# A change to a kernel

A Trainium2 kernel in Tile for eight cores. Each change is traced through the code before it is run; then its result is given, and at the end why.

## The inputs

From the reference program:

~~~python
kernel_name = 'mk_xattn_seq_d1_seqx_r2_4e2fd5'
_drawn_inputs = setup_float32
def setup_float32(seed: int=0):
    np.random.seed(seed)
    _w = jnp.asarray
    def _rec_inputs():
        import jax
        import jax.numpy as jnp
        _rk = jax.random.key(0)
        x = 7.22e-05 + 1 * jax.random.normal(jax.random.fold_in(_rk, 1), (32, 512, 512), jnp.float32)
        _lenS = 512 - jax.random.randint(jax.random.fold_in(_rk, 7), (32,), 0, max(1, 512 // 4) + 1, jnp.int32)
        _lenS2 = 512 - jax.random.randint(jax.random.fold_in(_rk, 8), (32,), 0, max(1, 512 // 4) + 1, jnp.int32)
        _ctx_1024P = jax.random.normal(jax.random.fold_in(_rk, 11), (32, 16, 512), jnp.float32)
        _ctx_1024c = jax.random.dirichlet(jax.random.fold_in(_rk, 511), 0.3 * jnp.ones((16,), jnp.float32), (32, 512))
        _ctx_1024t = jnp.einsum('bsk,bkd->bsd', _ctx_1024c, _ctx_1024P)
        _ctx_1024t = _ctx_1024t * jax.lax.rsqrt(jnp.mean(jnp.square(_ctx_1024t)) + 1e-12) * 0.953939
        ctx_1024 = 4.13588e-05 + 0.999923 * (_ctx_1024t + 0.3 * jax.random.normal(jax.random.fold_in(_rk, 611), (32, 512, 512), jnp.float32))
        return (x, ctx_1024)
    x, ctx_1024 = _rec_inputs()
    def _L0_xattn_setup():
        import jax, jax.numpy as jnp
        import numpy as np
        NH = 16
        key = jax.random.key(0)
        ks = jax.random.split(key, 5)
        B, N, D = (4, 1024, 512)
        return {'tgt': jax.random.normal(ks[0], (B, N, D), dtype=jnp.float32), 'memory': jax.random.normal(ks[1], (B, N, D), dtype=jnp.float32), 'Wq': jax.random.normal(ks[2], (D, D), dtype=jnp.float32) * (1.0 / np.sqrt(D)), 'Wk': jax.random.normal(ks[3], (D, D), dtype=jnp.float32) * (1.0 / np.sqrt(D)), 'Wv': jax.random.normal(ks[4], (D, D), dtype=jnp.float32) * (1.0 / np.sqrt(D))}
    _L0_xattn_all = _L0_xattn_setup()
    _L0_xattn_in = {k: v for k, v in _L0_xattn_all.items() if k in ('Wq', 'Wk', 'Wv')}
    del _L0_xattn_all
    return {'x': x, 'ctx_1024': ctx_1024, 'L0_xattn_Wq': _L0_xattn_in['Wq'], 'L0_xattn_Wk': _L0_xattn_in['Wk'], 'L0_xattn_Wv': _L0_xattn_in['Wv']}
def setup_float32(seed=0):
    import zlib
    import numpy as np
    out = dict(_drawn_inputs(seed))
    spreads = {}
    factors = {}
    for name, (base, spread) in spreads.items():
        noise = np.random.default_rng([zlib.crc32(name.encode()), seed]).standard_normal(out[name].shape)
        drawn = base * np.exp(spread * noise) if base else spread * noise
        out[name] = jnp.asarray(drawn.astype(out[name].dtype))
    for name, factor in factors.items():
        out[name] = (out[name] * factor).astype(out[name].dtype)
    return out
def setup_inputs():
    return {k: jnp.asarray(v).astype(jnp.bfloat16) for k, v in setup_float32(0).items()}
~~~

## The kernel

This version passes the check below.

~~~python
import math
from concourse import bass, mybir
from concourse.libnrt import (
    PhysicalAddress,
    get_dma_mask_from_physical,
    logical_to_physical_core_id,
)
from concourse.masks import make_identity
BF = mybir.dt.bfloat16
F32 = mybir.dt.float32
ACTF = mybir.ActivationFunctionType
ALU = mybir.AluOpType
AX = mybir.AxisListType
P = 128
D = 512
NT = 8
ROWS = 64
SCALE = 1.0 / math.sqrt(32.0)
GROUPS = ((1, 2), (4, 6), (2, 4), (6, 8))
STAGES = ((0,), (1, 2), (3, 4), (5, 6), (7,))
NS = len(STAGES)
NG = len(GROUPS)
NSEM_DST = 4 + NG * (NS - 1)
NX = 4
LATE = (NS - 2, NS - 1)
def input_shard_spec():
    shard = (("core_a", "core_b", "hbm"), None)
    return {"L0_xattn_Wq": shard, "L0_xattn_Wk": shard, "L0_xattn_Wv": shard}
def kernel(tc, ins, outs):
    nc = tc.nc
    x, ctx = ins["x"], ins["ctx_1024"]
    wq, wk, wv = ins["L0_xattn_Wq"], ins["L0_xattn_Wk"], ins["L0_xattn_Wv"]
    out = outs[0]
    with (
        tc.tile_pool(name="sb", bufs=1) as sb,
        tc.tile_pool(name="work", bufs=2) as work,
        tc.tile_pool(name="ps_tp", bufs=3, space=bass.MemoryType.PSUM) as ps_tp,
        tc.tile_pool(name="ps_s", bufs=2, space=bass.MemoryType.PSUM) as ps_s,
        tc.tile_pool(name="ps_k", bufs=1, space=bass.MemoryType.PSUM) as ps_k,
        tc.tile_pool(name="ps_sm", bufs=2, space=bass.MemoryType.PSUM) as ps_sm,
    ):
        ident = sb.tile([P, P], BF, name="ident")
        zeros = sb.tile([P, D], BF, name="zeros")
        wq3 = sb.tile([32, 2, D], BF, name="wq3")
        wk3 = sb.tile([32, 2, D], BF, name="wk3")
        wv3 = sb.tile([32, 2, D], BF, name="wv3")
        ctxs = sb.tile([P, 4, D], BF, name="ctxs")
        x0s = sb.tile([P, 4, D], BF, name="x0s")
        wkT = sb.tile([P, 4, 64], BF, name="wkT")
        wqT = sb.tile([P, 4, 64], BF, name="wqT")
        wvT = sb.tile([P, 4, 64], BF, name="wvT")
        ctxT = [sb.tile([P, 4, P], BF, name=f"ctxT{kb}") for kb in range(4)]
        kTa = sb.tile([64, 3, P], BF, name="kTa")
        kTb = sb.tile([64, P], BF, name="kTb")
        qbd = [sb.tile([64, 2, ROWS], BF, name=f"qbd{t}") for t in range(NT)]
        hmask = sb.tile([64, 2], F32, name="hmask")
        vaug = sb.tile([P, 4, 65], BF, name="vaug")
        warm = sb.tile([P, 1], F32, name="warm")
        xa = sb.tile([P, D], BF, name="xa")
        xe = sb.tile([P, NX, D], BF, name="xe")
        dst_r1 = sb.tile([P, D], BF, name="dst_r1")
        dst_e1 = [sb.tile([P, NX // 2, D], BF, name=f"dst_e1_{i}") for i in range(2)]
        dst_far = sb.tile([P, 6, D], BF, name="dst_far")
        xs, dst = [None], [None]
        att_all = [sb.tile([ROWS if s == NS - 1 else P, 8, 64], BF, name=f"att_all{s}") for s in range(NS)]
        for s in range(1, NS):
            rows = ROWS * len(STAGES[s])
            xs.append(sb.tile([rows, 8 if s in LATE else 4, D], BF, name=f"xs{s}"))
            dst.append([
                sb.tile([rows, hi - (0 if s in LATE and g == 0 else lo), 4 * D], BF, name=f"dst{s}_{g}")
                for g, (lo, hi) in enumerate(GROUPS)
            ])
        shared = [a[:] for a in att_all] + [d[:] for per in dst[1:] for d in per]
        shared += [dst_r1[:], dst_e1[0][:], dst_e1[1][:], dst_far[:]]
        with (
            tc.manual_schedule(),
            tc.collective(
                replica_groups=[list(range(8))], shared_outs=shared, sems=NS + NSEM_DST + 1
            ) as cc,
        ):
            sem_att = cc.sems[:NS]
            sem_r1, sem_e1a, sem_e1b, sem_far = cc.sems[NS : NS + 4]
            sem_dst = [None] + [cc.sems[NS + 4 + NG * s : NS + 4 + NG * (s + 1)] for s in range(NS - 1)]
            sem_loc = cc.sems[NS + NSEM_DST]
            loc = {"bc": 0, "src": []}
            for kb in range(4):
                nc.sync.dma_start(out=ctxs[:, kb], in_=ctx[0, kb * P : (kb + 1) * P])
            nc.sync.dma_start(out=x0s[:, 0], in_=x[0, 0:P])
            for w3, w in ((wk3, wk), (wq3, wq), (wv3, wv)):
                nc.sync.dma_start(out=w3[:], in_=w[:, :].rearrange("(a p) d -> p a d", p=32))
            nc.sync.dma_start(out=x0s[:, 1:4], in_=x[0, P:512].rearrange("(a p) d -> p a d", p=P))
            make_identity(nc, ident[:])
            nc.vector.memset(zeros[:], 0.0)
            nc.vector.memset(warm[:], 0.0)
            nc.scalar.activation(warm[:], warm[:], ACTF.Exp)
            nc.vector.memset(vaug[:, :, 64:65], 1.0)
            nc.vector.memset(hmask[:], 0.0)
            nc.vector.memset(hmask[0:32, 0:1], SCALE)
            nc.vector.memset(hmask[32:64, 1:2], SCALE)
            for s in LATE:
                nc.gpsimd.memset(xs[s][:], 0.0)
            pid = nc.sync.partition_id()
            pid_p = nc.gpsimd.partition_id()
            def load(s):
                r0 = ROWS * STAGES[s][0]
                nc.sync.dma_start(out=xs[s][:], in_=x[bass.ds(4 * pid, 4), r0 : r0 + P].rearrange("b p d -> p b d"))
            load(1)
            nc.sync.dma_start(out=xa[:], in_=x[bass.ds(2 * pid, 2), 0:ROWS])
            for d in range(2):
                nc.sync.dma_start(
                    out=xe[64 * d : 64 * d + 64],
                    in_=x[bass.ds(16 + 8 * (pid & 1) + NX * d, NX), 0:ROWS].rearrange("b p d -> p b d"),
                )
            load(2)
            def load_late(s):
                r0 = ROWS * STAGES[s][0]
                rows = ROWS * len(STAGES[s])
                nc.vector.memset(xs[s][:, 0, 0:1], 0.0)
                nc.vector.memset(xs[s][:, 4, 0:1], 0.0)
                nc.sync.dma_start(
                    out=xs[s][:, 4:8], cond=(pid != 0),
                    in_=x[bass.ds(4 * pid, 4), r0 : r0 + rows].rearrange("b p d -> p b d"),
                )
                nc.sync.dma_start(
                    out=xs[s][:, 0:4], cond=(pid == 1),
                    in_=x[0:4, r0 : r0 + rows].rearrange("b p d -> p b d"),
                )
            def dummies(n):
                ps = ps_s.tile([P, D], F32, name="s", tag="s")
                for _ in range(n):
                    nc.tensor.matmul(ps[:], lhsT=zeros[:, 0:P], rhs=zeros[:], start=True, stop=True)
            def w_tr(src, dst_, copy):
                ps = ps_tp.tile([P, 4, P], BF, name="tps", tag="tps")
                for a in range(2):
                    for c in range(4):
                        nc.tensor.transpose(
                            ps[:, c, 32 * a : 32 * a + 32], src[:, a, c * P : (c + 1) * P], ident[0:32, 0:32]
                        )
                copy(dst_[:], ps[:, :, 0:64])
            def tr(src):
                ps = ps_tp.tile([P, 4, P], BF, name="tps", tag="tps")
                for c in range(4):
                    nc.tensor.transpose(ps[:, c], src[:, c * P : (c + 1) * P], ident[:])
                return ps
            def x_tr(qb, copy):
                ps = tr(x0s[:, qb])
                x0T = work.tile([P, 4, P], BF, name="x0T", tag="x0T")
                copy(x0T[:], ps[:])
                return x0T
            def q_proj(qb, x0T):
                ps = ps_sm.tile([P, 4, 64], F32, name="qps", tag="sm")
                q = ps[0:64, 0:2]
                for c in range(4):
                    nc.tensor.matmul(q, lhsT=wqT[:, c], rhs=x0T[:, c], start=(c == 0), stop=(c == 3))
                def split(i):
                    nc.vector.tensor_mul(
                        qbd[2 * qb + i][:],
                        ps[0:64, i : i + 1].to_broadcast([64, 2, ROWS]),
                        hmask[:].unsqueeze(2).to_broadcast([64, 2, ROWS]),
                    )
                return (lambda: split(0)), (lambda: split(1))
            def k_proj(ps, kb):
                for c in range(4):
                    nc.tensor.matmul(ps, lhsT=wkT[:, c], rhs=ctxT[kb][:, c], start=(c == 0), stop=(c == 3))
            def softmax(s):
                nm = work.tile([P, 1], F32, name="nm", tag="nm")
                nc.vector.tensor_reduce(nm[:], s[:], axis=AX.X, op=ALU.max, negate=True)
                p = work.tile([P, D], BF, name="p", tag="p")
                nc.scalar.activation(p[:], s[:], ACTF.Exp, bias=nm[:], scale=1.0)
                return p
            def scores(t):
                s = ps_s.tile([P, D], F32, name="s", tag="s")
                q = qbd[t][:].rearrange("p h q -> p (h q)")
                nc.tensor.matmul(s[:, 0 : 3 * P], lhsT=q, rhs=kTa[:].rearrange("p a b -> p (a b)"), start=True, stop=True)
                nc.tensor.matmul(s[:, 3 * P : 4 * P], lhsT=q, rhs=kTb[:], start=True, stop=True)
                return s
            def p_tr(p, copy):
                ps = ps_tp.tile([P, 4, P], BF, name="tps", tag="tps")
                for kc in range(4):
                    nc.tensor.transpose(ps[:, kc], p[:, kc * P : (kc + 1) * P], ident[:])
                pt = work.tile([P, 4, P], BF, name="pt", tag="pt")
                copy(pt[:], ps[:])
                return pt
            def pv_mm(pt):
                pv = ps_sm.tile([P, 4, 64], F32, name="pv", tag="sm")
                pv = pv[:].rearrange("p a b -> p (a b)")
                for kc in range(4):
                    nc.tensor.matmul(pv[:, 0:65], lhsT=pt[:, kc], rhs=vaug[:, kc], start=(kc == 0), stop=(kc == 3))
                return pv
            def norm(s, slot, pv):
                att = sb.tile([P, 64], BF, name=f"att{s}_{slot}")
                rec = work.tile([P, 1], F32, name="rec", tag="rec")
                nc.vector.reciprocal(rec[:], pv[:, 64:65])
                nc.vector.tensor_scalar_mul(att[:], pv[:, 0:64], rec[:, 0:1])
                return att
            def bcast(s, slot, att):
                inc = 0
                for h in range(2):
                    for d in range(2) if s == 0 else (slot,):
                        inc += cc.remote_dma_broadcast_einops(
                            att_all[s][64 * d : 64 * d + 64, :, 32 * h : 32 * h + 32],
                            att[64 * h : 64 * h + 64, 32 * h : 32 * h + 32],
                            remote_sem=sem_att[s], repeat="R p f -> S p R f", local_sem=sem_loc,
                        )
                        loc["bc"] += nc.gpsimd.remote_dma_broadcast_local_sem_inc
                loc["src"].append(att[:])
                return inc
            def acquire_att(s, inc):
                cc.wait_inc(sem_att[s], inc, acquire=[att_all[s][:]])
            def add_to(s, t):
                a = att_all[s][:].rearrange("p r f -> p (r f)")
                if len(t.shape) == 3:
                    a = a.unsqueeze(1).to_broadcast([t.shape[0], t.shape[1], D])
                nc.vector.tensor_add(t, t, a)
            def add(s):
                for j in range(0, xs[s].shape[1], 2):
                    add_to(s, xs[s][:, j : j + 2])
            def switch(body):
                for arm in tc.SwitchCoreId([mybir.EngineType.Pool], n=128):
                    lg = arm.logical
                    r = lg % 8
                    phys = lambda q: logical_to_physical_core_id(
                        lg - r + q, arm.node_id_4, trn_type="TRN2"
                    )
                    mask = lambda q: get_dma_mask_from_physical(phys(q), phys(0))
                    count = lambda lo, hi: sum(bin(mask(q)).count("1") for q in range(lo, hi))
                    def put(dst_, src, sem):
                        pa = PhysicalAddress.from_phys(phys(0))
                        cc.remote_dma(
                            dst_, src, remote_sem=sem, local_sem=sem_loc,
                            pid=pa.pnc, routing_id=pa.rid, dma_engine_mask=mask(r),
                        )
                    body(r, count, put)
            def send0(r, count, put):
                if r == 0:
                    cc.wait_inc(sem_r1, count(1, 2), acquire=[dst_r1[:]])
                    cc.wait_inc(sem_far, count(2, 8), acquire=[dst_far[:]])
                elif r == 1:
                    put(dst_r1[:], xa[:], sem_r1)
                else:
                    put(dst_far[:, r - 2], xa[:], sem_far)
            def send0e(i):
                sem = (sem_e1a, sem_e1b)[i]
                def body(r, count, put):
                    if r == 0:
                        cc.wait_inc(sem, count(1, 2), acquire=[dst_e1[i][:]])
                    elif r == 1:
                        put(
                            dst_e1[i][:].rearrange("p j d -> p (j d)"),
                            xe[:, 2 * i : 2 * i + 2].rearrange("p j d -> p (j d)"), sem,
                        )
                return body
            def send(s, last=False):
                def body(r, count, put):
                    if r == 0:
                        for g, (lo, hi) in enumerate(GROUPS):
                            cc.wait_inc(sem_dst[s][g], count(lo, hi), acquire=[dst[s][g][:]])
                    else:
                        g = [i for i, (lo, hi) in enumerate(GROUPS) if lo <= r < hi][0]
                        src = xs[s][:] if s not in LATE or r == 1 else xs[s][:, 4:8]
                        to = dst[s][g][:] if s in LATE and r == 1 else dst[s][g][:, r - GROUPS[g][0]]
                        if s in LATE and r == 1:
                            to = to.rearrange("p r f -> p (r f)")
                        put(to, src.rearrange("p j d -> p (j d)"), sem_dst[s][g])
                    if last:
                        n_local, srcs = loc["bc"], list(loc["src"])
                        if r:
                            n_local += count(r, r + 1) * (NS + 2 * (r == 1))
                            srcs += [xa[:]] + [t[:] for t in xs[1:]] + ([xe[:]] if r == 1 else [])
                        cc.wait_inc(sem_loc, n_local, acquire_for_writing=srcs, block_collective=True)
                switch(body)
            def put_out(dst_, src, pool=False):
                if pool:
                    nc.gpsimd.dma_start(out=dst_, in_=src, cond=(pid_p == 0))
                else:
                    nc.sync.dma_start(out=dst_, in_=src, cond=(pid == 0))
            def store(s, g):
                r0 = ROWS * STAGES[s][0]
                rows = ROWS * len(STAGES[s])
                lo, hi = (0, 1) if g < 0 else GROUPS[g]
                if s in LATE and g == 0:
                    lo = 0
                src = xs[s][:] if g < 0 else dst[s][g][:].rearrange("p r (j d) -> p (r j) d", j=4)
                put_out(out[4 * lo : 4 * hi, r0 : r0 + rows].rearrange("b p d -> p b d"), src)
            def store_xe(j, pool=False):
                put_out(out[16 + j : 24 : NX, 0:ROWS], xe[:, j], pool)
            def store_e1(j, pool=False):
                put_out(out[24 + j : 32 : NX, 0:ROWS], dst_e1[j // 2][:, j % 2], pool)
            def store0_far(d):
                put_out(out[4 + d : 16 : 2, 0:ROWS].rearrange("b p d -> p b d"), dst_far[64 * d : 64 * d + 64])
            V, A = nc.vector.tensor_copy, nc.scalar.copy
            dummies(4)
            for kb in range(4):
                V(ctxT[kb][:], tr(ctxs[:, kb])[:])
            x0T = x_tr(0, V)
            w_tr(wk3, wkT, A)
            w_tr(wq3, wqT, V)
            kpa = ps_k.tile([64, 3, P], F32, name="kpa")
            kpb = ps_sm.tile([P, 4, 64], F32, name="kpb", tag="sm")
            kpb = kpb[0:64, 0:2]
            k_proj(kpa[:, 0], 0)
            k_proj(kpa[:, 1], 1)
            q0, q1 = q_proj(0, x0T)
            k_proj(kpa[:, 2], 2)
            k_proj(kpb, 3)
            q0()
            A(kTa[:], kpa[:])
            V(kTb[:].rearrange("p (a b) -> p a b", a=2), kpb)
            w_tr(wv3, wvT, A)
            probs = {}
            sc0 = scores(0)
            q1()
            sc1 = scores(1)
            probs[0] = softmax(sc0)
            probs[1] = softmax(sc1)
            vps = ps_sm.tile([P, 4, 64], F32, name="vps", tag="sm")
            for kb in range(4):
                for c in range(4):
                    nc.tensor.matmul(
                        vps[:, kb], lhsT=ctxT[kb][:, c], rhs=wvT[:, c], start=(c == 0), stop=(c == 3)
                    )
            A(vaug[:, :, 0:64], vps[:])
            x0T = x_tr(1, V)
            pt0 = p_tr(probs.pop(0), V)
            q2, q3 = q_proj(1, x0T)
            q2()
            pv0 = pv_mm(pt0)
            pt1 = p_tr(probs.pop(1), A)
            sc2 = scores(2)
            acquire_att(0, bcast(0, 0, norm(0, 0, pv0)))
            q3()
            probs[2] = softmax(sc2)
            pv1 = pv_mm(pt1)
            add_to(0, xa[:])
            switch(send0)
            put_out(out[0:2, 0:ROWS], xa[:], True)
            for j in range(2):
                add_to(0, xe[:, j])
            store_xe(0, True)
            store_xe(1)
            switch(send0e(0))
            add_to(0, xe[:, 2:4])
            att1 = norm(1, 0, pv1)
            pv2 = pv_mm(p_tr(probs.pop(2), A))
            att2 = norm(1, 1, pv2)
            store_xe(2, True)
            acquire_att(1, bcast(1, 0, att1) + bcast(1, 1, att2))
            store_xe(3)
            switch(send0e(1))
            put_out(out[2:4, 0:ROWS], dst_r1[:])
            add(1)
            send(1)
            store_e1(0, True)
            store_e1(1)
            store_e1(2, True)
            store_e1(3)
            for d in range(2):
                store0_far(d)
            store(1, -1)
            store(1, 0)
            load_late(3)
            def prepare(qb):
                for f in q_proj(qb, x_tr(qb, A)):
                    f()
            def attend(s):
                inc = 0
                for t in STAGES[s]:
                    if t not in probs:
                        probs[t] = softmax(scores(t))
                for slot, t in enumerate(STAGES[s]):
                    inc += bcast(s, slot, norm(s, slot, pv_mm(p_tr(probs.pop(t), A))))
                acquire_att(s, inc)
            prepare(2)
            attend(2)
            prepare(3)
            attend(3)
            attend(4)
            load_late(4)
            add(2)
            send(2)
            store(1, 1)
            store(2, -1)
            store(2, 0)
            store(1, 2)
            store(1, 3)
            store(2, 1)
            add(3)
            send(3)
            store(3, 0)
            store(2, 2)
            store(2, 3)
            store(3, 1)
            add(4)
            send(4, True)
            store(4, 0)
            store(3, 2)
            store(3, 3)
            store(4, 1)
            store(4, 2)
            store(4, 3)
~~~

## The check

Each version is built for the chip and then run in the instruction-level simulator with its race detector on. The run must end, and the outputs must be finite and agree with the reference within bounds. A version can fail by a data race, a semaphore race, a deadlock, NaN or inf, wrong values, a read of memory that it has not written, or a refusal by the build. The simulator fills memory that was never written with NaN and refuses most reads of bytes that still belong to an earlier tile. Tile gives a tile its slot at its first write; tiles of one tag take their slots in the order in which the code first writes them, while other ready work may be reordered; a deadlock over slots is found when the kernel is built. The race detector takes semaphore waits and drains, with what follows from them, as order. Queue order serves between TensorE's matmuls and transposes, except in the row-tile case below; on another engine it does not order a compute instruction's write after an earlier compute instruction's read, whatever the distance. It also counts as data races, when nothing orders them, two engines on one PSUM bank and 32-partition quadrant, reads included; two matmuls from different row tiles of one tiling mode into one bank and quadrant; and two Pool instructions in which different Q7 cores both read or both write the same 16 partitions, the cores being counted from each operand's start partition. A wait on an engine's compute instruction covers its earlier compute instructions. Most reads of SBUF or PSUM bytes last written under another tensor's name are refused, padding included.

## Change 1, to the kernel above

~~~diff
--- before.py
+++ after.py
@@ -50,11 +50,10 @@
         wqT = sb.tile([P, 4, 64], BF, name="wqT")
         wvT = sb.tile([P, 4, 64], BF, name="wvT")
         ctxT = [sb.tile([P, 4, P], BF, name=f"ctxT{kb}") for kb in range(4)]
-        kTa = sb.tile([64, 3, P], BF, name="kTa")
-        kTb = sb.tile([64, P], BF, name="kTb")
+        kT = [sb.tile([64, n, P], BF, name=f"kT{i}") for i, n in enumerate((2, 1, 1))]
         qbd = [sb.tile([64, 2, ROWS], BF, name=f"qbd{t}") for t in range(NT)]
         hmask = sb.tile([64, 2], F32, name="hmask")
-        vaug = sb.tile([P, 4, 65], BF, name="vaug")
+        vs = sb.tile([P, 4, 64], BF, name="vs")
         warm = sb.tile([P, 1], F32, name="warm")
         xa = sb.tile([P, D], BF, name="xa")
         xe = sb.tile([P, NX, D], BF, name="xe")
@@ -93,7 +92,6 @@
             nc.vector.memset(zeros[:], 0.0)
             nc.vector.memset(warm[:], 0.0)
             nc.scalar.activation(warm[:], warm[:], ACTF.Exp)
-            nc.vector.memset(vaug[:, :, 64:65], 1.0)
             nc.vector.memset(hmask[:], 0.0)
             nc.vector.memset(hmask[0:32, 0:1], SCALE)
             nc.vector.memset(hmask[32:64, 1:2], SCALE)
@@ -147,6 +145,23 @@
                 x0T = work.tile([P, 4, P], BF, name="x0T", tag="x0T")
                 copy(x0T[:], ps[:])
                 return x0T
+            def x_tr_half(i, copy):
+                ps = ps_tp.tile([P, 4, P], BF, name="tps", tag="tps")
+                half = slice(64 * i, 64 * i + 64)
+                for c in range(4):
+                    nc.tensor.transpose(ps[:, c, 0:64], x0s[half, 0, c * P : (c + 1) * P], ident[half, half])
+                x0T = sb.tile([P, 4, ROWS], BF, name=f"x0Th{i}")
+                copy(x0T[:], ps[:, :, 0:64])
+                return x0T
+            def q_half(t, x0T):
+                ps = ps_sm.tile([P, 4, 64], F32, name="qps", tag="sm")
+                for c in range(4):
+                    nc.tensor.matmul(ps[0:64, 0], lhsT=wqT[:, c], rhs=x0T[:, c], start=(c == 0), stop=(c == 3))
+                nc.vector.tensor_mul(
+                    qbd[t][:],
+                    ps[0:64, 0:1].to_broadcast([64, 2, ROWS]),
+                    hmask[:].unsqueeze(2).to_broadcast([64, 2, ROWS]),
+                )
             def q_proj(qb, x0T):
                 ps = ps_sm.tile([P, 4, 64], F32, name="qps", tag="sm")
                 q = ps[0:64, 0:2]
@@ -162,36 +177,44 @@
             def k_proj(ps, kb):
                 for c in range(4):
                     nc.tensor.matmul(ps, lhsT=wkT[:, c], rhs=ctxT[kb][:, c], start=(c == 0), stop=(c == 3))
-            def softmax(s):
+            def softmax(t, s):
                 nm = work.tile([P, 1], F32, name="nm", tag="nm")
                 nc.vector.tensor_reduce(nm[:], s[:], axis=AX.X, op=ALU.max, negate=True)
                 p = work.tile([P, D], BF, name="p", tag="p")
-                nc.scalar.activation(p[:], s[:], ACTF.Exp, bias=nm[:], scale=1.0)
-                return p
+                den = work.tile([P, 1], F32, name="den", tag="den")
+                nc.scalar.activation(p[:], s[:], ACTF.Exp, bias=nm[:], scale=1.0, accum_out=den[:])
+                probs[t] = p, den
             def scores(t):
                 s = ps_s.tile([P, D], F32, name="s", tag="s")
                 q = qbd[t][:].rearrange("p h q -> p (h q)")
-                nc.tensor.matmul(s[:, 0 : 3 * P], lhsT=q, rhs=kTa[:].rearrange("p a b -> p (a b)"), start=True, stop=True)
-                nc.tensor.matmul(s[:, 3 * P : 4 * P], lhsT=q, rhs=kTb[:], start=True, stop=True)
+                k0 = 0
+                for k in kT:
+                    n = k.shape[1] * P
+                    nc.tensor.matmul(
+                        s[:, k0 : k0 + n], lhsT=q, rhs=k[:].rearrange("p a b -> p (a b)"), start=True, stop=True
+                    )
+                    k0 += n
                 return s
-            def p_tr(p, copy):
+            def p_tr(t, copy):
+                p, den = probs.pop(t)
                 ps = ps_tp.tile([P, 4, P], BF, name="tps", tag="tps")
                 for kc in range(4):
                     nc.tensor.transpose(ps[:, kc], p[:, kc * P : (kc + 1) * P], ident[:])
                 pt = work.tile([P, 4, P], BF, name="pt", tag="pt")
                 copy(pt[:], ps[:])
-                return pt
-            def pv_mm(pt):
+                rec = work.tile([P, 1], F32, name="rec", tag="rec", bufs=3)
+                nc.vector.reciprocal(rec[:], den[:])
+                return pt, rec
+            def pv_mm(pt_rec):
+                pt, rec = pt_rec
                 pv = ps_sm.tile([P, 4, 64], F32, name="pv", tag="sm")
-                pv = pv[:].rearrange("p a b -> p (a b)")
                 for kc in range(4):
-                    nc.tensor.matmul(pv[:, 0:65], lhsT=pt[:, kc], rhs=vaug[:, kc], start=(kc == 0), stop=(kc == 3))
-                return pv
-            def norm(s, slot, pv):
+                    nc.tensor.matmul(pv[:, 0], lhsT=pt[:, kc], rhs=vs[:, kc], start=(kc == 0), stop=(kc == 3))
+                return pv, rec
+            def norm(s, slot, pv_rec):
+                pv, rec = pv_rec
                 att = sb.tile([P, 64], BF, name=f"att{s}_{slot}")
-                rec = work.tile([P, 1], F32, name="rec", tag="rec")
-                nc.vector.reciprocal(rec[:], pv[:, 64:65])
-                nc.vector.tensor_scalar_mul(att[:], pv[:, 0:64], rec[:, 0:1])
+                nc.vector.tensor_scalar_mul(att[:], pv[:, 0], rec[:, 0:1])
                 return att
             def bcast(s, slot, att):
                 inc = 0
@@ -289,64 +312,73 @@
             def store0_far(d):
                 put_out(out[4 + d : 16 : 2, 0:ROWS].rearrange("b p d -> p b d"), dst_far[64 * d : 64 * d + 64])
             V, A = nc.vector.tensor_copy, nc.scalar.copy
+            probs = {}
             dummies(4)
             for kb in range(4):
                 V(ctxT[kb][:], tr(ctxs[:, kb])[:])
-            x0T = x_tr(0, V)
             w_tr(wk3, wkT, A)
+            x0T = x_tr_half(0, V)
             w_tr(wq3, wqT, V)
-            kpa = ps_k.tile([64, 3, P], F32, name="kpa")
-            kpb = ps_sm.tile([P, 4, 64], F32, name="kpb", tag="sm")
-            kpb = kpb[0:64, 0:2]
-            k_proj(kpa[:, 0], 0)
-            k_proj(kpa[:, 1], 1)
-            q0, q1 = q_proj(0, x0T)
-            k_proj(kpa[:, 2], 2)
-            k_proj(kpb, 3)
-            q0()
-            A(kTa[:], kpa[:])
-            V(kTb[:].rearrange("p (a b) -> p a b", a=2), kpb)
+            kp0 = ps_k.tile([64, 2, P], F32, name="kp0")
+            kp1 = ps_s.tile([P, D], F32, name="s", tag="s")
+            kp2 = ps_sm.tile([P, 4, 64], F32, name="kp2", tag="sm")
+            kp2 = kp2[0:64, 0:2]
+            k_proj(kp0[:, 0], 0)
+            k_proj(kp0[:, 1], 1)
+            A(kT[0][:], kp0[:])
+            q_half(0, x0T)
+            k_proj(kp1[0:64, 0:P], 2)
+            A(kT[1][:, 0], kp1[0:64, 0:P])
+            k_proj(kp2, 3)
+            V(kT[2][:, 0].rearrange("p (a b) -> p a b", a=2), kp2)
             w_tr(wv3, wvT, A)
-            probs = {}
             sc0 = scores(0)
-            q1()
-            sc1 = scores(1)
-            probs[0] = softmax(sc0)
-            probs[1] = softmax(sc1)
+            softmax(0, sc0)
+            x0T = x_tr_half(1, V)
             vps = ps_sm.tile([P, 4, 64], F32, name="vps", tag="sm")
             for kb in range(4):
                 for c in range(4):
                     nc.tensor.matmul(
                         vps[:, kb], lhsT=ctxT[kb][:, c], rhs=wvT[:, c], start=(c == 0), stop=(c == 3)
                     )
-            A(vaug[:, :, 0:64], vps[:])
-            x0T = x_tr(1, V)
-            pt0 = p_tr(probs.pop(0), V)
+            q_half(1, x0T)
+            sc1 = scores(1)
+            pt0 = p_tr(0, V)
+            A(vs[:], vps[:])
+            x0T = x_tr(1, A)
+            pv0 = pv_mm(pt0)
             q2, q3 = q_proj(1, x0T)
+            acquire_att(0, bcast(0, 0, norm(0, 0, pv0)))
+            softmax(1, sc1)
             q2()
-            pv0 = pv_mm(pt0)
-            pt1 = p_tr(probs.pop(1), A)
             sc2 = scores(2)
-            acquire_att(0, bcast(0, 0, norm(0, 0, pv0)))
-            q3()
-            probs[2] = softmax(sc2)
-            pv1 = pv_mm(pt1)
             add_to(0, xa[:])
             switch(send0)
-            put_out(out[0:2, 0:ROWS], xa[:], True)
+            put_out(out[0:2, 0:ROWS], xa[:])
+            softmax(2, sc2)
             for j in range(2):
                 add_to(0, xe[:, j])
             store_xe(0, True)
             store_xe(1)
             switch(send0e(0))
+            q3()
             add_to(0, xe[:, 2:4])
-            att1 = norm(1, 0, pv1)
-            pv2 = pv_mm(p_tr(probs.pop(2), A))
-            att2 = norm(1, 1, pv2)
+            att1 = norm(1, 0, pv_mm(p_tr(1, A)))
+            att2 = norm(1, 1, pv_mm(p_tr(2, A)))
             store_xe(2, True)
             acquire_att(1, bcast(1, 0, att1) + bcast(1, 1, att2))
             store_xe(3)
             switch(send0e(1))
+            x2 = x_tr(2, A)
+            q4, q5 = q_proj(2, x2)
+            q4()
+            q5()
+            sc3 = scores(3)
+            softmax(3, sc3)
+            x3 = x_tr(3, A)
+            q6, q7 = q_proj(3, x3)
+            q6()
+            q7()
             put_out(out[2:4, 0:ROWS], dst_r1[:])
             add(1)
             send(1)
@@ -359,23 +391,13 @@
             store(1, -1)
             store(1, 0)
             load_late(3)
-            def prepare(qb):
-                for f in q_proj(qb, x_tr(qb, A)):
-                    f()
-            def attend(s):
+            for s in range(2, NS):
                 inc = 0
-                for t in STAGES[s]:
-                    if t not in probs:
-                        probs[t] = softmax(scores(t))
                 for slot, t in enumerate(STAGES[s]):
-                    inc += bcast(s, slot, norm(s, slot, pv_mm(p_tr(probs.pop(t), A))))
+                    if t + 1 < NT:
+                        softmax(t + 1, scores(t + 1))
+                    inc += bcast(s, slot, norm(s, slot, pv_mm(p_tr(t, A))))
                 acquire_att(s, inc)
-            prepare(2)
-            attend(2)
-            prepare(3)
-            attend(3)
-            attend(4)
-            load_late(4)
             add(2)
             send(2)
             store(1, 1)
@@ -384,10 +406,11 @@
             store(1, 2)
             store(1, 3)
             store(2, 1)
+            load_late(4)
             add(3)
             send(3)
+            store(2, 2)
             store(3, 0)
-            store(2, 2)
             store(2, 3)
             store(3, 1)
             add(4)
~~~

### Trace

**Step 1, the hunks.**
- `kTa`/`kTb` become `kT` of 2, 1 and 1 blocks. `vaug` [P,4,65] becomes `vs` [P,4,64], and the memset of ones goes.
- New `x_tr_half` (tag tps, tiles `x0Th0/1`) and `q_half` (tag sm).
- `softmax(t, s)` adds `accum_out=den`; `scores` loops over `kT`; `p_tr` pops `probs` and makes `rec` with bufs=3; `pv_mm` and `norm` follow.
- Main order: `kp0` in ps_k, `kp1` under tag s, `kp2` under tag sm; softmax(1) and softmax(2) later; queries 4 to 7 earlier; `put_out(out[0:2])` moves to the sync queue.
- The stage loop replaces `prepare`/`attend`; `load_late(4)` moves after `store(2, 1)`; `store(2, 2)` and `store(3, 0)` swap.

**Step 2, key blocks.** Are all 512 keys covered? `k.shape[1] * P` gives 256, 128, 128, so k0 runs 0, 256, 384, 512. Block 0 is `kp0[:, 0]` and `kp0[:, 1]`, block 1 is `kp1[0:64, 0:P]` (kb 2), block 2 is `kp2` (kb 3). The copies write every element of each kT tile: `A(kT[0][:], kp0[:])`, `A(kT[1][:, 0], ...)`, and `V(kT[2][:, 0]...)` with 2×64 = 128 columns. The score bank holds 512 fp32, one full bank. The three `start=True` matmuls clear bits over the bank, but none accumulates later, so no data is lost. As the Trainium skill's PSUM page says, that flag clears bits and not data.

**Step 3, half transposes.** Does i=1 read legal operands? Source `x0s[64:128, 0, ...]` and `ident[64:128, 64:128]` both start at partition 64. The latter is the lower diagonal block, an identity. Output `ps[:, c, 0:64]` is [128,64], an even bf16 run, which suits the paired writes of a transpose. The copy reads only `ps[:, :, 0:64]`, all written. `q_half` gives `ps[0:64, 0]` for 64 queries, the same columns `split(i)` once used.

Different row tiles into one bank? Slots of tps: ctx 0,1,2,0; wk 1; half 0 slot 2; wq 0; wv 1; half 1 slot 2. So half 0 (rows 0–63) and half 1 (rows 64–127) do meet in one bank, and queue order alone would not serve. Between them `copy(x0T[:], ps[:, :, 0:64])` on VectorE must read half 0 before the slot is released, and PE waits for that copy, already for `q_half(0, x0T)`. The order is by semaphore.

**Step 4, tag s, two slots.** First writes: dummies, kp1, sc0, sc1, sc2, sc3, then scores(4) to scores(7). sc0 needs the dummies finished. sc1 needs `A(kT[1][:, 0], ...)`, earlier on ACT. sc2 needs softmax(0), sc3 needs softmax(1), scores(4) needs softmax(2); each stands earlier in the code. `kp1` is written and read in [0:64, 0:128] only. No cycle.

**Step 5, tag sm, two slots.** `kp2` is named before `q_half(0)` but first written after it. Order: q half 0, kp2, vps, q half 1, pv0, qps for 2/3, pv1, pv2, qps for 4/5 and so on. vps needs q half 0's `tensor_mul`; q half 1 needs the copy of kp2; pv0 needs `A(vs[:], vps[:])`, placed before `pv_mm(pt0)`. qps for 2/3 needs q half 1's multiply. It stays held until `q3()`, but no sm tile is first written meanwhile; pv1 takes pv0's slot, released by norm(0), and pv2 takes the qps slot after `q3()`. Closed.

**Step 6, work tags.** p and den have two slots. p2 reuses p0: transposes and `reciprocal` in `p_tr(0)` precede softmax(2). p3 follows `p_tr(1)`. In the loop, t=3 first makes p4, in p2's slot, freed by `p_tr(2)`; t=4 makes p5 in p3's slot, freed one trip before; t=6 makes p7 after `p_tr(5)`. t=7 makes none because `t + 1 < NT` fails. Every `probs.pop(t)` follows its `softmax(t, ...)`: 0, 1, 2 and 3 before the loop, the rest one ahead. rec has three slots and at most one or two live values.

**Step 7, denominator.** Is `den` the row sum? The activation pages describe an accumulator output that sums fp32 results along the free dimension; here that is 512 keys for each of 128 (head, query) rows. It is F32, so low-precision accumulation does not arise. The ones column used bf16-rounded p; the fp32 sum differs only by averaged rounding. The bias `nm` is still the negated maximum, so den ≥ about 1 and the reciprocal stays finite. ACT writes den and VectorE reads it through a tracked tile. `vs` is written whole by `A(vs[:], vps[:])` before pv0, so dropping the memset leaves no unwritten column.

**Step 8, queries.** scores(2) follows `q2()`, scores(3) follows `q3()` and precedes nothing it needs; scores(4) to (7) follow `q4` to `q7`. qbd 0 and 1 come from `q_half`. x0T under work has three users in two slots; x_tr(3) reuses x_tr(1)'s, long consumed by q_proj(1).

**Step 9, collectives.** Do counts or Pool order change? Bcasts remain stage 0, two for stage 1, then 3,4 / 5,6 / 7, each followed by its `acquire_att`. `loc` is filled before `send(4, True)`. VectorE's `add_to(0, xa[:])` waits on remote stage-0 data, but every core issues its bcast(0) from work preceding that wait. softmax(2) behind it feeds only stage 1. No cross-core cycle.

**Step 10, queue moves.** The xa store on sync uses `pid`, a sync value, and reads xa after the tracked add. `load_late(4)` now waits behind stores of stages 1 and 2, whose sends need only add(1) and add(2); xs[4] is first consumed by add(4), later. The initial gpsimd memset of xs[4] is ordered ahead of the VectorE memsets and the loads by tile tracking. The store swap touches different rows of out.

**Step 11, space.** PSUM is 3+2+1+2 = 8 banks; kp0 is 1 KiB in its bank. SBUF comes to roughly 197 KiB, with about 1 KiB of growth from the x0Th tiles, against about 208 KiB. The bufs=3 argument on one tag is not documented in the printed lines, and the Trainium skill does not say.

**Step 12, weighing.** No fault was found. The riskiest new access is half 1's transposes from row tile 64 into the bank half 0 used, closed by `copy(x0T[:], ps[:, :, 0:64])` and the slot release behind it. The forecast is a pass, with residual doubt on the `accum_out` and `bufs=3` builder details.

Verdict before the run: it passes the check (chance of passing: 84 in 100).

### Result

The version passed the check.

## Why change 1 passed

A near version was refused by the build:

~~~text
ValueError: Not enough space for pool "ps_sm" with 4 kb per partition, max_allocated=0 in MemoryType.PSUM. There was 0 banks left
Pool allocated at kernel.py:48
~~~

From that version to this one:

~~~diff
--- before.py
+++ after.py
@@ -320,13 +320,16 @@
             x0T = x_tr_half(0, V)
             w_tr(wq3, wqT, V)
-            kps = [ps_k.tile([64, k.shape[1], P], F32, name=f"kps{i}") for i, k in enumerate(kT)]
-            k_proj(kps[0][:, 0], 0)
-            k_proj(kps[0][:, 1], 1)
-            A(kT[0][:], kps[0][:])
+            kp0 = ps_k.tile([64, 2, P], F32, name="kp0")
+            kp1 = ps_s.tile([P, D], F32, name="s", tag="s")
+            kp2 = ps_sm.tile([P, 4, 64], F32, name="kp2", tag="sm")
+            kp2 = kp2[0:64, 0:2]
+            k_proj(kp0[:, 0], 0)
+            k_proj(kp0[:, 1], 1)
+            A(kT[0][:], kp0[:])
             q_half(0, x0T)
-            k_proj(kps[1][:, 0], 2)
-            A(kT[1][:], kps[1][:])
-            k_proj(kps[2][:, 0], 3)
-            V(kT[2][:], kps[2][:])
+            k_proj(kp1[0:64, 0:P], 2)
+            A(kT[1][:, 0], kp1[0:64, 0:P])
+            k_proj(kp2, 3)
+            V(kT[2][:, 0].rearrange("p (a b) -> p a b", a=2), kp2)
             w_tr(wv3, wvT, A)
             sc0 = scores(0)
~~~

The easiest place to break is the PSUM budget for the keys, now projected in three pieces. The pools take `ps_tp` 3 slots, `ps_s` 2, `ps_k` 1 and `ps_sm` 2; each tile pads to one 2 KiB bank, so all 8 banks are used and none is spare.

The near version made three separately named tiles, `kps0` to `kps2`, in `ps_k`. Names are default tags and `bufs=1` gives each its own slot, so `ps_k` took 3 banks: 3+2+3 = 8. The message then reports `ps_sm` asking for 4 kb, two banks, with "0 banks left"; the sum was 10.

Here only `kp0` lives in `ps_k`. `kp1 = ps_s.tile([P, D], F32, name="s", tag="s")` and `kp2` with `tag="sm"` borrow slots of existing tags and add no bank. The borrowing is safe because each is drained early. `A(kT[1][:, 0], kp1[0:64, 0:P])` frees the bank that `sc1` takes, and the VectorE copy into `kT[2]` frees the one `q_half(1, x0T)` takes, both before those writes in code order, so no slot cycle forms.

The deciding rule, eight 2 KiB banks per partition with a tile padded to a bank, comes from the PSUM skill page and the pool rules; the message confirms the overflow.

The trace in hindsight. Step 11 decided the budget: "3+2+1+2 = 8 banks", which is right; steps 4 and 5 closed the borrowed slots. No trace step that bears on the verdict is false. One clause of step 3 is loose: "the same columns `split(i)` once used" holds for the queries, but in PSUM `split(1)` read `ps[0:64, 1:2]`, where `q_half` always uses `ps[0:64, 0:1]` of its own tile. The SBUF sum recounts to about 197 KiB, and the two `x0Th` tiles do add 1 KiB. The final step named the half-1 transposes as the riskiest access, whereas the near run shows that the tight place was the bank count. The pass settles for this builder and simulator the doubts about `accum_out` and `bufs=3` on one tag; step 11 left the latter open as undocumented rather than guessing. On a chip: not run.

To carry over. When a change splits a PSUM result into more tiles, count banks per tag times `bufs` over all pools. If it borrows an existing tag instead, find the copy that frees each borrowed slot before the tile that reuses that slot is written.
